# Moving the spread of the attention and FFN bias rows from the prologue into the first chunk's tile loads on the sync queue

A Trainium2 kernel in raw Bass, reviewed for correctness before it was run.

## The reference

~~~python
import numpy as np
import jax
import jax.numpy as jnp
def _softmax(x, axis=-1):
    return jax.nn.softmax(x, axis=axis)
def _gelu(x):
    return jax.nn.gelu(x, approximate=True)
def _silu(x):
    return jax.nn.silu(x)
def _sigmoid(x):
    return jax.nn.sigmoid(x)
def _layernorm(x, axis=-1, eps=1e-05):
    m = jnp.mean(x, axis=axis, keepdims=True)
    v = jnp.var(x, axis=axis, keepdims=True)
    return (x - m) / jnp.sqrt(v + eps)
def _scatter_add(tgt, idx, src, axis=0):
    return tgt.at[idx].add(src)
def _segment_sum(src, seg, n):
    return jax.ops.segment_sum(src, seg, n)
kernel_name = 'mk_hybrid_d1_jaxref_r8_16f0fa'
def setup_inputs(seed: int=0):
    np.random.seed(seed)
    _w = jnp.asarray
    def _L0_attn_a_setup():
        import jax, jax.numpy as jnp
        import numpy as np
        EPS = 1e-06
        def rmsnorm(y, w):
            return y * jax.lax.rsqrt(jnp.mean(y * y, axis=-1, keepdims=True) + EPS) * w
        def apply_rope_cumangle(z, cum_angle):
            B, T, H, N = z.shape
            zp = z.reshape(B, T, H, N // 2, 2)
            cos = jnp.cos(cum_angle)[..., None]
            sin = jnp.sin(cum_angle)[..., None]
            z0, z1 = (zp[..., 0], zp[..., 1])
            out = jnp.stack([z0 * cos - z1 * sin, z0 * sin + z1 * cos], axis=-1)
            return out.reshape(B, T, H, N)
        key = jax.random.key(seed)
        ks = jax.random.split(key, 6)
        B, T, D = (2, 128, 128)
        H, P, N = (8, 64, 128)
        d_inner = H * P
        x = jax.random.normal(ks[0], (B, T, D), dtype=jnp.float32)
        in_proj_w = jax.random.normal(ks[1], (d_inner, D), dtype=jnp.float32) * (1.0 / np.sqrt(D))
        sel_proj_w = jax.random.normal(ks[2], (2 * H * N + 3 * H, D), dtype=jnp.float32) * (1.0 / np.sqrt(D))
        out_proj_w = jax.random.normal(ks[3], (D, d_inner), dtype=jnp.float32) * (1.0 / np.sqrt(d_inner))
        A_log = jnp.log(jnp.arange(1, H + 1, dtype=jnp.float32))
        dt_bias = jax.random.normal(ks[4], (H,), dtype=jnp.float32) * 0.5
        rms_weight = jnp.ones((d_inner,), dtype=jnp.float32)
        return {'x': x, 'in_proj_w': in_proj_w, 'sel_proj_w': sel_proj_w, 'out_proj_w': out_proj_w, 'A_log': A_log, 'dt_bias': dt_bias, 'rms_weight': rms_weight}
    _L0_attn_a_in = _L0_attn_a_setup()
    def _L0_attn_b_setup():
        import jax, jax.numpy as jnp
        import numpy as np
        NUM_HEADS = 16
        CHUNK_SIZE = 64
        NEG_INF = -1000000000.0
        def chunk_mask(seq_len, chunk_size):
            idx = jnp.arange(seq_len)
            cid = idx // chunk_size
            future = idx[None, :] > idx[:, None]
            diff_chunk = cid[None, :] != cid[:, None]
            return future & diff_chunk
        key = jax.random.key(seed)
        k1, k2, k3 = jax.random.split(key, 3)
        S, B, E = (256, 2, 128)
        x = jax.random.normal(k1, (S, B, E), dtype=jnp.float32)
        in_proj_w = jax.random.normal(k2, (3 * E, E), dtype=jnp.float32) * E ** (-0.5)
        in_proj_b = jnp.zeros((3 * E,), dtype=jnp.float32)
        out_proj_w = jax.random.normal(k3, (E, E), dtype=jnp.float32) * E ** (-0.5)
        out_proj_b = jnp.zeros((E,), dtype=jnp.float32)
        return {'x': x, 'in_proj_w': in_proj_w, 'in_proj_b': in_proj_b, 'out_proj_w': out_proj_w, 'out_proj_b': out_proj_b}
    _L0_attn_b_in = _L0_attn_b_setup()
    def _L0_ffn_setup():
        import jax, jax.numpy as jnp
        import numpy as np
        THRESH_FACTOR = 0.7
        def ternary_quantize(w):
            delta = THRESH_FACTOR * jnp.mean(jnp.abs(w))
            return jnp.where(w > delta, 1.0, jnp.where(w < -delta, -1.0, 0.0)).astype(w.dtype)
        key = jax.random.key(seed)
        k1, k2, k3 = jax.random.split(key, 3)
        B, S, D_IN, D_OUT = (8, 512, 128, 128)
        inp = {'input': jax.random.normal(k1, (B, S, D_IN), dtype=jnp.float32), 'weight': jax.random.normal(k2, (D_OUT, D_IN), dtype=jnp.float32) * (1.0 / np.sqrt(D_IN)), 'alpha': jnp.ones((1,), dtype=jnp.float32), 'bias': jax.random.normal(k3, (D_OUT,), dtype=jnp.float32) * (1.0 / np.sqrt(D_IN))}
        return inp
    _L0_ffn_in = _L0_ffn_setup()
    _d = {'L0_attn_a_x': _L0_attn_a_in['x'], 'L0_attn_a_in_proj_w': _L0_attn_a_in['in_proj_w'], 'L0_attn_a_sel_proj_w': _L0_attn_a_in['sel_proj_w'], 'L0_attn_a_out_proj_w': _L0_attn_a_in['out_proj_w'], 'L0_attn_a_A_log': _L0_attn_a_in['A_log'], 'L0_attn_a_dt_bias': _L0_attn_a_in['dt_bias'], 'L0_attn_a_rms_weight': _L0_attn_a_in['rms_weight'], 'L0_attn_b_in_proj_w': _L0_attn_b_in['in_proj_w'], 'L0_attn_b_in_proj_b': _L0_attn_b_in['in_proj_b'], 'L0_attn_b_out_proj_w': _L0_attn_b_in['out_proj_w'], 'L0_attn_b_out_proj_b': _L0_attn_b_in['out_proj_b'], 'L0_ffn_weight': _L0_ffn_in['weight'], 'L0_ffn_alpha': _L0_ffn_in['alpha'], 'L0_ffn_bias': _L0_ffn_in['bias']}
    _x0 = _d['L0_attn_a_x']
    _d['L0_attn_a_x'] = jax.random.normal(jax.random.fold_in(jax.random.key(seed), 1), (8, 512, 128), dtype=_x0.dtype)
    del _x0
    return _d
def reference(L0_attn_a_x, L0_attn_a_in_proj_w, L0_attn_a_sel_proj_w, L0_attn_a_out_proj_w, L0_attn_a_A_log, L0_attn_a_dt_bias, L0_attn_a_rms_weight, L0_attn_b_in_proj_w, L0_attn_b_in_proj_b, L0_attn_b_out_proj_w, L0_attn_b_out_proj_b, L0_ffn_weight, L0_ffn_alpha, L0_ffn_bias):
    def _L0_attn_a_ref(x, in_proj_w, sel_proj_w, out_proj_w, A_log, dt_bias, rms_weight):
        import jax, jax.numpy as jnp
        import numpy as np
        EPS = 1e-06
        def rmsnorm(y, w):
            return y * jax.lax.rsqrt(jnp.mean(y * y, axis=-1, keepdims=True) + EPS) * w
        def apply_rope_cumangle(z, cum_angle):
            B, T, H, N = z.shape
            zp = z.reshape(B, T, H, N // 2, 2)
            cos = jnp.cos(cum_angle)[..., None]
            sin = jnp.sin(cum_angle)[..., None]
            z0, z1 = (zp[..., 0], zp[..., 1])
            out = jnp.stack([z0 * cos - z1 * sin, z0 * sin + z1 * cos], axis=-1)
            return out.reshape(B, T, H, N)
        B, T, D = x.shape
        H = A_log.shape[0]
        d_inner = in_proj_w.shape[0]
        P = d_inner // H
        N = (sel_proj_w.shape[0] - 3 * H) // (2 * H)
        u = (x @ in_proj_w.T).reshape(B, T, H, P)
        sel = x @ sel_proj_w.T
        B_proj = sel[..., :H * N].reshape(B, T, H, N)
        C_proj = sel[..., H * N:2 * H * N].reshape(B, T, H, N)
        scal = sel[..., 2 * H * N:].reshape(B, T, 3, H)
        dt = jax.nn.softplus(scal[:, :, 0] + dt_bias)
        lam = jax.nn.sigmoid(scal[:, :, 1])
        theta = scal[:, :, 2]
        cum_angle = jnp.cumsum(dt * theta, axis=1)
        B_proj = apply_rope_cumangle(B_proj, cum_angle)
        C_proj = apply_rope_cumangle(C_proj, cum_angle)
        A_neg = -jnp.exp(A_log)
        def step(carry, inp):
            h, Bx_prev = carry
            u_t, dt_t, lam_t, Bp_t, Cp_t = inp
            alpha = jnp.exp(dt_t * A_neg)
            beta = (1.0 - lam_t) * dt_t * alpha
            gamma = lam_t * dt_t
            Bx_t = u_t[:, :, :, None] * Bp_t[:, :, None, :]
            h = alpha[:, :, None, None] * h + beta[:, :, None, None] * Bx_prev + gamma[:, :, None, None] * Bx_t
            y_t = jnp.einsum('bhpn,bhn->bhp', h, Cp_t)
            return ((h, Bx_t), y_t)
        h0 = jnp.zeros((B, H, P, N), x.dtype)
        xs = (jnp.moveaxis(u, 1, 0), jnp.moveaxis(dt, 1, 0), jnp.moveaxis(lam, 1, 0), jnp.moveaxis(B_proj, 1, 0), jnp.moveaxis(C_proj, 1, 0))
        _, ys = jax.lax.scan(step, (h0, jnp.zeros_like(h0)), xs)
        y = jnp.moveaxis(ys, 0, 1).reshape(B, T, H * P)
        y = rmsnorm(y, rms_weight)
        return y @ out_proj_w.T
    def _L0_attn_b_ref(x, in_proj_w, in_proj_b, out_proj_w, out_proj_b):
        import jax, jax.numpy as jnp
        import numpy as np
        NUM_HEADS = 16
        CHUNK_SIZE = 64
        NEG_INF = -1000000000.0
        def chunk_mask(seq_len, chunk_size):
            idx = jnp.arange(seq_len)
            cid = idx // chunk_size
            future = idx[None, :] > idx[:, None]
            diff_chunk = cid[None, :] != cid[:, None]
            return future & diff_chunk
        S, B, E = x.shape
        H = NUM_HEADS
        D = E // H
        qkv = x @ in_proj_w.T + in_proj_b
        q, k, v = jnp.split(qkv, 3, axis=-1)
        q = q.reshape(S, B, H, D)
        k = k.reshape(S, B, H, D)
        v = v.reshape(S, B, H, D)
        scale = 1.0 / jnp.sqrt(jnp.asarray(D, dtype=x.dtype))
        scores = jnp.einsum('sbhd,tbhd->bhst', q * scale, k)
        mask = chunk_mask(S, CHUNK_SIZE)
        scores = jnp.where(mask[None, None, :, :], NEG_INF, scores)
        attn = jax.nn.softmax(scores, axis=-1)
        out = jnp.einsum('bhst,tbhd->sbhd', attn, v).reshape(S, B, E)
        return out @ out_proj_w.T + out_proj_b
    def _L0_ffn_ref(input, weight, alpha, bias):
        import jax, jax.numpy as jnp
        import numpy as np
        THRESH_FACTOR = 0.7
        def ternary_quantize(w):
            delta = THRESH_FACTOR * jnp.mean(jnp.abs(w))
            return jnp.where(w > delta, 1.0, jnp.where(w < -delta, -1.0, 0.0)).astype(w.dtype)
        w_ternary = ternary_quantize(weight)
        w_eff = w_ternary * alpha
        out = jnp.einsum('bsd,od->bso', input, w_eff) + bias
        return out
    x = L0_attn_a_x
    x = x + _L0_attn_a_ref(_layernorm(x, axis=-1), L0_attn_a_in_proj_w, L0_attn_a_sel_proj_w, L0_attn_a_out_proj_w, L0_attn_a_A_log, L0_attn_a_dt_bias, L0_attn_a_rms_weight)
    x = x + _L0_ffn_ref(_layernorm(x, axis=-1), L0_ffn_weight, L0_ffn_alpha, L0_ffn_bias)
    x = x + _L0_attn_b_ref(_layernorm(x, axis=-1), L0_attn_b_in_proj_w, L0_attn_b_in_proj_b, L0_attn_b_out_proj_w, L0_attn_b_out_proj_b)
    x = x + _L0_ffn_ref(_layernorm(x, axis=-1), L0_ffn_weight, L0_ffn_alpha, L0_ffn_bias)
    return x
_drawn_inputs = setup_inputs
def setup_inputs(seed=0):
    import zlib
    import numpy as np
    out = dict(_drawn_inputs(seed))
    spreads = {'L0_attn_a_rms_weight': (1.0, 0.2),
     'L0_attn_b_in_proj_b': (0.0, 0.615),
     'L0_attn_b_out_proj_b': (0.0, 0.8)}
    factors = {'L0_ffn_bias': 3.977}
    for name, (base, spread) in spreads.items():
        noise = np.random.default_rng([zlib.crc32(name.encode()), seed]).standard_normal(out[name].shape)
        drawn = base * np.exp(spread * noise) if base else spread * noise
        out[name] = jnp.asarray(drawn.astype(out[name].dtype))
    for name, factor in factors.items():
        out[name] = (out[name] * factor).astype(out[name].dtype)
    return out
~~~

## The kernel before

This version passed the check below.

Parts that the change does not touch are left out, as marked.

~~~python
from contextlib import ExitStack
import numpy as np
import concourse.bass as bass
from concourse import mybir
F32 = mybir.dt.float32
ALU = mybir.AluOpType
ACT = mybir.ActivationFunctionType
AX = mybir.AxisListType
BF16 = mybir.dt.bfloat16
F32R = mybir.dt.float32r
P = 128
NB = 8
NC = 4
NT = NB * NC
H = 8
HH = 4
N = 128
PD = 64
D = 128
UNITS = 2 * NB
AH = 16
AD = D // AH
BIAS_Q, BIAS_KV, BIAS_F, BIAS_O = 0, 4 * D, 8 * D, 12 * D
BIAS = 16 * D
SC = 48
COS, SIN, BAND, SW, CD = 0, 8, 16, 32, 40
EPS_LN, EPS_RMS = 1e-5, 1e-6
TERNARY = 0.7
TWO_PI = 2.0 * np.pi
ROUND = 1.5 * 2.0 ** 23
WARM_STATS, WARM_NORM, WARM_SCALARS, WARM_ANGLE, WARM_LAST = 4, 1, 4, 2, 2
USES = [[("T", g), ("F", g), ("T", 2 + g), ("KV", 2 * g), ("KV", 2 * g + 1), ("Q", g),
         ("T", 4 + g), ("O", g), ("T", 6 + g), ("F", 2 + g)] for g in range(2)]
VSTEPS = ["stats0", "var0", "stats1", "var1", "max", "sub", "sum", "rec", "onorm", "stats2", "var2"]
GSTEPS = ["ms", "rr"] + [f"{n}{k}" for k in range(3) for n in ("ve", "nm", "rs", "sh")]
XSTEPS = ["x1", "ffn0", "attn", "ffn1"]
PLACE = {"rr:0": 10.583, "load:0": 12.708, "x1:0": 14.425, "var0:0": 14.875, "rs0:0": 15.333, "xn0:0": 15.647,
# ... lines 38 to 54 left out
ENDING = {f"{n}{m}" for m in range(2 * NB) for n in ("prod", "red")}
# ... lines 56 to 86 left out
FIRST_INTER = UNITS - 1
LEAD = 2
# ... lines 89 to 101 left out
def numbered(steps):
    return {name: at + 1 for at, name in enumerate(steps) if name is not None}
PA = numbered(["scal_w"] + [n for c in range(NC) for n in (("xn", c, 0), ("T", c, 0), ("T", c, 1))] +
              [("W", 0), ("W", 2), "a", "abs", ("W", 1), "es", "ez", "lz", "alpha", ("W", 3), "w_out", ("W", 4), "dec", "cd", "suf",
               "rows_a", "rows", "mean", "sin", "packed", ("W", 6), ("W", 7)])
PV = numbered(["even", ("bn", 0), ("aggr", 0), ("bn", 1), ("aggr", 1), ("xn", 0, 1), ("bn", 2), ("aggr", 2), ("xn", 1, 1),
# ... lines 108 to 111 left out
PP = numbered(["scal_w"] + [n for c in range(NC) for n in ([("T", c, 0), ("T", c, 1)] + ([("W", 0), ("W", 2)] if c == NC - 1 else []) +
                                                           [("scal", c, 0), ("scal", c, 1)])] +
              [("W", g) for g in (1, 3, 5, 4)] + ["phi", "cums", "rows", "shifts", ("W", 6), ("W", 7)])
PG = numbered([n for c in range(NC) for n in (("ve", c), ("mean", c), ("rs", c), ("sh", c))] +
              ["rms", "above", "below", "tern"])
TV = numbered([("q", 0), ("q", 1), ("s", 0), ("q", 2), ("s", 1), ("s", 2), ("s", 3), ("max", 0), ("sub", 0), ("q", 4), ("s", 4),
# ... lines 118 to 122 left out
TA = numbered([("qc", 0), "V", ("qc", 1), ("e", 0), ("acc", 0), ("acc", 1), ("e", 1), ("acc", 2), ("acc", 3)] +
              [("t", p) for p in range(4)])
TP = numbered([("acc", 0), ("acc", 1), ("O", 0), ("O", 1), ("acc", 2), ("acc", 3), ("O", 2), ("O", 3), ("t", 0), ("t", 1), ("F", 0), ("F", 1),
               ("t", 2), ("t", 3), ("F", 2), ("F", 3)])
TG = numbered([("q", 3), ("q", 7), ("v", 2), ("v", 3), ("ve", 0), ("rs", 0), ("ve", 1), ("rs", 1), ("v", 4),
# ... lines 128 to 132 left out
def hybrid_block(nc, x, in_w, sel_w, out_w, a_log, dt_bias, rms_w, qkv_w, qkv_b, ob_w, ob_b, f_w, f_alpha, f_b, out):
    ctx = ExitStack()
    with ctx:
        def sb(name, shape):
            return ctx.enter_context(nc.sbuf_tensor(name, shape, F32))
        def sem(name):
            return ctx.enter_context(nc.semaphore(name))
# ... lines 140 to 144 left out
        alpha_rows = nc.dram_tensor("alpha_rows", [NT * H, P], F32, kind="Internal").ap()
        xT_rows = nc.dram_tensor("xT_rows", [NT, D, P], F32, kind="Internal").ap()
        decay_rows = nc.dram_tensor("decay_rows", [NT * H, P], F32, kind="Internal").ap()
# ... lines 148 to 155 left out
        bandm = sb("bandm", [P, P])
        even = sb("even", [P, 2])
        mhalf = sb("mhalf", [P, NB])
        zeros = sb("zeros", [P, P])
        w_sel_hi = ctx.enter_context(nc.sbuf_tensor("w_sel_hi", [P, 2 * H * N], F32R))
        w_sel_lo = ctx.enter_context(nc.sbuf_tensor("w_sel_lo", [P, 2 * H * N], F32R))
        w_in_hi = ctx.enter_context(nc.sbuf_tensor("w_in_hi", [P, H * PD], F32R))
        w_in_lo = ctx.enter_context(nc.sbuf_tensor("w_in_lo", [P, H * PD], F32R))
        w_scal = sb("w_scal", [P, P])
        w_out = sb("w_out", [P, 4, D])
        w_qkv = sb("w_qkv", [P, 3 * D])
        w_of = sb("w_of", [P, 2, D])
        bias3 = ctx.enter_context(nc.sbuf_tensor("bias3", [3, BIAS], BF16))
        ones3 = ctx.enter_context(nc.sbuf_tensor("ones3", [3, P], BF16))
        rms_c = sb("rms_c", [P, 4])
        dtb = sb("dtb", [P, H])
        alog = sb("alog", [P, H])
        a_pos = sb("a_pos", [P, H])
        alpha_c = sb("alpha_c", [P, 1])
        turned = sb("turned", [P, NT * P])
        xnT = turned[:].rearrange("p (j t) -> p j t", t=P)
        scal = sb("scal", [P, NT, 24])
        packed = sb("packed", [P, NT, SC])
        small = sb("small", [P, 24, NT * H])
        stats4 = sb("stats4", [P, NC, NB, 6])
        mv4 = sb("mv4", [P, NC, NB, 2])
        rstd4 = sb("rstd4", [P, NC, NB])
        shift4 = sb("shift4", [P, NC, NB])
        rows_sb = sb("rows_sb", [P, 2, 2, P])
        fsm = sb("fsm", [P, 4])
        area = sb("area", [P, 9216])
        x_all = area[:, 0:4096].rearrange("p (j d) -> p j d", d=D)
        sel_raw = area[:, 4096:6144].rearrange("p (r d) -> p r d", d=D)
        scal_raw = area[:, 6144:6272]
        in_raw = area[:, 6272:6784].rearrange("p (r d) -> p r d", d=D)
        out_raw = area[:, 6784:7296]
        qkv_raw = area[:, 7296:7680].rearrange("p (r d) -> p r d", d=D)
        ob_raw = area[:, 7680:7808]
        f_raw = area[:, 7808:7936]
        f_abs = area[:, 7936:8064]
        f_lo = area[:, 8064:8192]
        f_tern = area[:, 8192:8320]
        ks = area[:, 0:1024].rearrange("p (s e) -> p s e", s=NB)
        vals = area[:, 2048:3072].rearrange("p (e r) -> p e r", r=NB)
        vals_last = area[:, 2048:3072].rearrange("p (r e) -> p r e", r=NB)
        xres = area[:, 3072:4096].rearrange("p (s d) -> p s d", s=NB)
        xn = area[:, 4096:5120].rearrange("p (s d) -> p s d", s=NB)
        xnT_f = area[:, 5120:6144].rearrange("p (s d) -> p s d", s=NB)
        prod = area[:, 6144:8192].rearrange("p (k e) -> p k e", k=2)
        att = area[:, 8192:9216]
        att_s = att.rearrange("p (s h r) -> p s h r", s=NB, r=NB)
        amax = sb("amax", [P, NB, AH])
        asum = sb("asum", [P, NB, AH])
        rr_f = sb("rr_f", [P, NB])
        stats_f = sb("stats_f", [P, NB, 6])
        mv_f = sb("mv_f", [P, NB, 2])
        carrier = sb("carrier", [P, 1])
        eps_ln = sb("eps_ln", [P, NB])
        eps_rms = sb("eps_rms", [P, NB])
        rs_f = sb("rs_f", [P, NB])
        sh_f = sb("sh_f", [P, NB])
        def two(name, cols):
            t = sb(name, [P, 2, cols])
            return [t[:, 0], t[:, 1]]
        xt = two("xt", P)
        xt_hi_both = ctx.enter_context(nc.sbuf_tensor("xt_hi", [P, 2, P], F32R))
        xt_lo_both = ctx.enter_context(nc.sbuf_tensor("xt_lo", [P, 2, P], F32R))
        xt_hi, xt_lo = [xt_hi_both[:, k] for k in range(2)], [xt_lo_both[:, k] for k in range(2)]
        sct = two("sct", SC)
        arow = two("arow", H * P)
        drow = two("drow", 4 * P)
        bc, bs, cc_, cs = ([turned[:, 1024 * m + 512 * k:1024 * m + 512 * k + 512] for k in range(2)] for m in range(4))
        bn, cn = two("bn", HH * N), two("cn", HH * N)
        bT_both, cT_both = sb("bT", [P, 2, HH * P]), sb("cT", [P, 2, HH * P])
        bT, cT = [bT_both[:, k] for k in range(2)], [cT_both[:, k] for k in range(2)]
        band, lmat, mmat = two("band", HH * P), two("lmat", HH * P), two("mmat", HH * P)
        u_nat = two("u_nat", H * PD)
        wu = two("wu", HH * PD)
        yinter = sb("yinter", [P, 2 * P])
        yT_both = sb("yT", [P, 8 * P])
        yT = [yT_both[:, 0:4 * P], yT_both[:, 4 * P:8 * P]]
        ysq = sb("ysq", [P, 4 * P])
        ysum = sb("ysum", [P, P])
        state = sb("state", [P, NB, H * PD])
        xn_pro = [t[:].rearrange("p a (b d) -> p (a b) d", d=D) for t in (bT_both, cT_both)]
        bias_row, bias_mid = ysq[0:5, 0:D], ysq[0:5, D:2 * D]
        bias_parts = [yT_both[0:5, D * k:D * k + D // 2].bitcast(BF16) for k in range(3)]
        oraw = sb("oraw", [P, NB, 132])
        q_last = sb("q_last", [P, 2, D])
        w_last = sb("w_last", [P, 3, AH * NB])
        wide = [turned[:, 1024 * k:1024 * k + 1024] for k in range(4)] + [prod[:, 0], prod[:, 1]] + arow
        ps = ctx.enter_context(nc.psum_tensor("ps", [P, 8, 512], F32))
        BK_B, BK_C, BK_T, BK_G, BK_Y, BK_F0, BK_M, BK_F1 = range(8)
        BK_F = (BK_F0, BK_F1)
        ld_x = [sem(f"ld_x{c}") for c in range(NC)]
        ld_scal, ld_sel, ld_w, ld_small = sem("ld_scal"), sem("ld_sel"), sem("ld_w"), sem("ld_small")
        ld_bias, bias_in, bias_split = sem("ld_bias"), sem("bias_in"), sem("bias_split")
        consts = sem("consts")
        pv, pg, pa, pp = sem("pro_vector"), sem("pro_gpsimd"), sem("pro_scalar"), sem("pro_tensor")
        rows_stored = sem("rows_stored")
        xT_first, xT_stored, xh_act, xl_dve = sem("xT_first"), sem("xT_stored"), sem("xh_act"), sem("xl_dve")
        packed_done = sem("packed_done")
        xt_in, sct_in = [sem("xt_in0"), sem("xt_in1")], [sem("sct_in0"), sem("sct_in1")]
        arow_in, drow_in = [sem("arow_in0"), sem("arow_in1")], [sem("drow_in0"), sem("drow_in1")]
        b_pe, c_pe, u_pe, tb_pe, tc_pe, g_pe = (sem(n) for n in ("b_pe", "c_pe", "u_pe", "tb_pe", "tc_pe", "g_pe"))
        y_pe, s_pe, o_pe = sem("y_pe"), sem("s_pe"), sem("o_pe")
        l_dve, m_dve, yi_dve, y_dve = (sem(n) for n in ("l_dve", "m_dve", "yi_dve", "y_dve"))
        s_dve, q_dve, o_dve = (sem(n) for n in ("s_dve", "q_dve", "o_dve"))
        bs_act, c_act, bT_act, cT_act, u_act, ysq_act = (sem(n) for n in ("bs_act", "c_act", "bT_act", "cT_act", "u_act", "ysq_act"))
        band_pool, bn_pool, cn_pool, wu_pool = sem("band_pool"), sem("bn_pool"), sem("cn_pool"), sem("wu_pool")
        f_red, f_prod = sem("f_red"), sem("f_prod")
        fx_in, rows_free, f_pe, f_q, f_T, f_x, f_exp, f_v, f_g, f_n = ([sem(f"{n}{g}") for g in range(2)] for n in (
            "fx_in", "rows_free", "f_pe", "f_q", "f_T", "f_x", "f_exp", "f_v", "f_g", "f_n"))
        tv, ta, tp, tg, out_done = (sem(n) for n in ("end_vector", "end_scalar", "end_tensor", "end_gpsimd", "out_done"))
        block = ctx.enter_context(nc.Block())
        def bank(k):
            return ps[:, k, :]
        def half(g):
            return slice(4 * g, 4 * g + 4)
        def pair(p):
            return slice(2 * p, 2 * p + 2)
        bank_of = [7, 3, 0, 2, 7, 4, 7, 3]
        scal_bank = [(3, 4), (5, 6)]
        (Z, AZ, EZ, LZ, RZ, DT, ES, LAM, OM, GAM, DEL, V, NLA, ALPHA, BETA, SPARE, PHI, R1, R2, DEC, SUF, G1, DIF, TMP) = (
            small[:, k, :] for k in range(24))
        def tiles(a):
            return a.rearrange("p (j h) -> p j h", h=H)
        @block.sync
        def _(sp):
            sp.dma_start(scal_raw, sel_w[2 * H * N + 3 * H - P:2 * H * N + 3 * H, :]).then_inc(ld_scal, 16)
            for c in range(NC):
                sp.dma_start(x_all[:, NB * c:NB * (c + 1), :], x_rows[c]).then_inc(ld_x[c], 16)
            def spread(v, n):
                return v.unsqueeze(0).broadcast_to([P, n])
            smalls = [(dtb[:], spread(dt_bias, H)), (alog[:], spread(a_log, H)),
                      (alpha_c[:], spread(f_alpha, 1))]
            for dst, src in smalls:
                sp.dma_start(dst, src).then_inc(ld_small, 16)
            with nc.allow_non_contiguous_dma("four columns of weights"):
                sp.dma_start(rms_c[:], rms_w.rearrange("(j p) -> p j", p=P)).then_inc(ld_small, 16)
            sp.dma_start(bias_row[0:3], qkv_b.rearrange("(r d) -> r d", d=D)).then_inc(ld_bias, 16)
            sp.dma_start(bias_row[3:4], f_b.unsqueeze(0)).then_inc(ld_bias, 16)
            sp.dma_start(bias_row[4:5], ob_b.unsqueeze(0)).then_inc(ld_bias, 16)
            for j in range(2):
                sp.dma_start(sel_raw[N // 2 * j:N // 2 * (j + 1)],
                             sel_w[0:2 * H * N, :].rearrange("(r p j) d -> j p r d", j=2, p=N // 2)[j]).then_inc(ld_sel, 16)
            for dst, src in [(in_raw, in_w.rearrange("(r p) d -> p r d", p=P)), (out_raw, out_w),
                             (qkv_raw, qkv_w.rearrange("(r p) d -> p r d", p=P)), (ob_raw, ob_w), (f_raw, f_w)]:
                sp.dma_start(dst, src).then_inc(ld_w, 16)
            def store_turned(c):
                sp.wait_ge(pa, PA["T", c, 1])
                sp.dma_start(xT_rows[NB * c:NB * (c + 1)].rearrange("j d t -> d j t"),
                             xnT[:, NB * c:NB * (c + 1), :]).then_inc(xT_stored if c else xT_first, 16)
            store_turned(0)
            store_turned(1)
            sp.wait_ge(xT_first, 16)
            for b in range(2):
                sp.dma_start(xt[b], xT_rows[b]).then_inc(xt_in[b], 16)
            store_turned(2)
            store_turned(3)
            sp.wait_ge(bias_split, 5)
            for k, part in enumerate(bias_parts):
                for at, n, j, row in ((BIAS_Q, 1, 0, 0), (BIAS_KV, 2, 0, 1), (BIAS_KV, 2, 1, 2), (BIAS_F, 1, 0, 3), (BIAS_O, 1, 0, 4)):
                    sp.dma_start(bias3[k:k + 1, at:at + 4 * D].rearrange("o (r n d) -> o r n d", n=n, d=D)[:, :, j],
                                 part[row:row + 1].unsqueeze(1).broadcast_to([1, 4 // n, D])).then_inc(bias_in, 16)
            sp.wait_ge(pa, PA["rows"])
            for k in range(2):
                sp.dma_start(alpha_rows[P * k:P * (k + 1), :], rows_sb[:, 0, k, :]).then_inc(rows_stored, 16)
                sp.dma_start(decay_rows[P * k:P * (k + 1), :], rows_sb[:, 1, k, :]).then_inc(rows_stored, 16)
            def tile_loads(c, b):
                i2 = b % 2
                tile = NB * c + b
                if not (first_chunk(c) and b < 2):
                    after(sp, xl_dve, tile - 1)
                    sp.dma_start(xt[i2], xT_rows[tile]).then_inc(xt_in[i2], 16)
                after(sp, l_dve, 2 * (tile - 2) + 2)
                sp.dma_start(arow[i2], alpha_of_tile[tile].unsqueeze(0)
                             .broadcast_to([P, H * P])).then_inc(arow_in[i2], 16)
                after(sp, y_dve, 2 * (tile - 2) + 2)
                if has_state(c, 2 * (b - 2)):
                    after(sp, s_dve, 2 * (tile - 2) + 2)
                if not first_chunk(c) or b == NB - 1:
                    sp.dma_start(sct[i2], packed[:, tile, :]).then_inc(sct_in[i2], 16)
                rows = decay_of_tile[tile]
                for k in range(2):
                    sp.dma_start(drow[i2][64 * k:64 * k + 64].rearrange("p (r t) -> p r t", t=P),
                                 rows[k].unsqueeze(0).broadcast_to([64, 4, P])).then_inc(drow_in[i2], 16)
            sp.wait_ge(xT_stored, 16 * (NC - 1))
            sp.wait_ge(rows_stored, 64)
            for b in range(NB):
                if b == NB - 1:
                    sp.wait_ge(pv, PV["packed"])
                    sp.wait_ge(pa, PA["packed"])
                tile_loads(0, b)
            with sp.Fori(1, NC - 1) as c:
                for b in range(NB):
                    tile_loads(c, b)
            for b in range(NB):
                tile_loads(NC - 1, b)
            for p in range(4):
                sp.wait_ge(tv, TV["af", p])
                sp.dma_start(out_rows[NC - 1][:, pair(p)], xres[:, pair(p)]).then_inc(out_done, 16)
            sp.wait_ge(out_done, 64)
        def f_alone(use, c):
            name = use[0] + str(use[1])
            return isinstance(c, int) and c == NC - 1 and PLACE[name] >= UNITS
        def f_bank(use, c):
            g = half_of(use)
            if use[0] == "T" or not f_alone(use, c):
                return bank(BK_F[g])
            return bank([(BK_B, BK_C), (BK_G, BK_Y)][g][use[1] % 2 if use[0] == "KV" else 0])
        def q_bank(g):
            return bank(BK_F[g])
        def by_row(a):
            return a.rearrange("p (r e) -> p r e", r=NB)
        def scalars(c, k):
            return packed[:, k // 2] if first_chunk(c) else sct[(k // 2) % 2]
        def scalars_ready(eng, c, k):
            if not first_chunk(c):
                eng.wait_ge(sct_in[(k // 2) % 2], 16 * (NB // 2 * (c - 1) + k // 4 + 1 + (k // 2) % 2))
        def query_of(row):
            return row.unsqueeze(1).broadcast_to([P, NB, D])
        def weights_of(row):
            return row.unsqueeze(2).broadcast_to([P, NB * AH, AD])
        w_bank = [bank(BK_M), bank(BK_T)]
        acc_bank = [bank(BK_B), bank(BK_G), bank(BK_B), bank(BK_G)]
        o_bank = [bank(BK_C), bank(BK_Y), bank(BK_C), bank(BK_Y)]
        ffn_bank = [bank(BK_F0), bank(BK_M), bank(BK_F1), bank(BK_T)]
        @block.gpsimd
        def _(pool):
            def select(t, src, base, mult, step, op, fill):
                return pool.affine_select(out=t, in_=src, compare_op=op, fill=fill, base=base,
                                          pattern=[[step, P]], channel_multiplier=mult)
            pool.memset(zeros[:], 0.0)
            pool.memset(ones[:], 1.0)
            pool.memset(eps_ln[:], EPS_LN)
            pool.memset(eps_rms[:], H * PD * EPS_RMS)
            pool.memset(mhalf[:], -0.5).then_inc(consts, 1)
            pool.wait_ge(consts, 1)
            select(ident[:], zeros[:], 0, 1, -1, ALU.not_equal, 1.0).then_inc(consts, 1)
            select(upto[:], ones[:], 0, -1, 1, ALU.is_ge, 0.0)
            select(later[:], ones[:], 0, 1, -1, ALU.is_gt, 0.0)
            select(shift[:], zeros[:], -1, 1, -1, ALU.not_equal, 1.0)
            select(carry[:], zeros[:], P - 1, P, -1, ALU.not_equal, 1.0)
            pool.wait_ge(consts, 2)
            select(bandm[:], ident[:], 1, 1, -1, ALU.not_equal, 1.0).then_inc(consts, 1)
            for g in range(2):
                pool.memset(state[:, 4 * g:4 * g + 4], 0.0)
            count = 0
            def start_tick(ins, name):
                nonlocal count
                count += 1
                ins.then_inc(pg, 1)
                assert PG[name] == count, (name, count)
            for c in range(NC):
                pool.wait_ge(pv, PV["aggr", c])
                start_tick(pool.tensor_scalar(rstd4[:, c], mv4[:, c, :, 1], 1.0, EPS_LN, ALU.mult, ALU.add), ("ve", c))
                start_tick(pool.tensor_scalar(shift4[:, c], mv4[:, c, :, 0], -1.0, None, ALU.mult), ("mean", c))
                pool.wait_ge(pg, PG["ve", c])
                start_tick(pool.tensor_tensor(rstd4[:, c], rstd4[:, c], mhalf[:], ALU.pow), ("rs", c))
                pool.wait_ge(pg, PG["rs", c])
                start_tick(pool.tensor_tensor(shift4[:, c], shift4[:, c], rstd4[:, c], ALU.mult), ("sh", c))
            pool.wait_ge(pp, PP["T", NC - 1, 1])
            for g in range(2):
                pool.memset(ones3[:, P // 2 * g:P // 2 * (g + 1)], 1.0).then_inc(rows_free[g], 16)
            pool.wait_ge(ld_small, 64)
            start_tick(pool.tensor_scalar(rms_c[:], rms_c[:], float(np.sqrt(H * PD)), None, ALU.mult), "rms")
            pool.wait_ge(ld_bias, 48)
            pool.tensor_copy(bias_parts[0], bias_row).then_inc(bias_split, 1)
            pool.wait_ge(bias_split, 1)
            pool.tensor_tensor(bias_mid, bias_row, bias_parts[0], ALU.subtract).then_inc(bias_split, 1)
            pool.wait_ge(bias_split, 2)
            pool.tensor_copy(bias_parts[1], bias_mid).then_inc(bias_split, 1)
            pool.wait_ge(bias_split, 3)
            pool.tensor_tensor(bias_row, bias_mid, bias_parts[1], ALU.subtract).then_inc(bias_split, 1)
            pool.wait_ge(bias_split, 4)
            pool.tensor_copy(bias_parts[2], bias_row).then_inc(bias_split, 1)
            pool.wait_ge(xh_act, 1)
            pool.tensor_tensor(xt_lo[0], xt[0], xt_hi[0].bitcast(F32), ALU.subtract).then_inc(xl_dve, 1)
            pool.wait_ge(pa, PA["mean"])
            start_tick(pool.tensor_scalar(f_abs, f_raw, fsm[:, 1:2], alpha_c[:, 0:1], ALU.is_gt, ALU.mult), "above")
            start_tick(pool.tensor_scalar(f_lo, f_raw, fsm[:, 2:3], alpha_c[:, 0:1], ALU.is_lt, ALU.mult), "below")
            pool.wait_ge(pg, PG["below"])
            start_tick(pool.tensor_tensor(f_tern, f_abs, f_lo, ALU.subtract), "tern")
            def rotate(dst, by_cos, by_sin):
                out, zc, zs = (a.rearrange("p (h j n) -> p j h n", h=HH, j=2) for a in (dst, by_cos, by_sin))
                pool.tensor_tensor(out[:, 0], zc[:, 0], zs[:, 1], ALU.subtract)
                return pool.tensor_tensor(out[:, 1], zc[:, 1], zs[:, 0], ALU.add)
            def add_b(c, k):
                h, n = k % 2, UNITS * c + k
                pool.wait_ge(bs_act, n + 1)
                after(pool, tb_pe, n - 1)
                if has_state(c, k - 2):
                    after(pool, s_pe, n - 1)
                rotate(bn[h], bc[h], bs[h]).then_inc(bn_pool, 1)
            def band_of(c, k):
                h, i2, n = k % 2, (k // 2) % 2, UNITS * c + k
                if first_chunk(c):
                    pool.wait_ge(pv, PV["band"])
                scalars_ready(pool, c, k)
                after(pool, l_dve, n - 1)
                mask = bandm[:].rearrange("p (a k) -> p a k", k=2).unsqueeze(1).broadcast_to([P, HH, P // 2, 2])
                vals = scalars(c, k)[:, BAND + 2 * HH * h:BAND + 2 * HH * (h + 1)].rearrange("p (h k) -> p h k", k=2)
                pool.tensor_tensor(band[h].rearrange("p (h a k) -> p h a k", h=HH, k=2), mask,
                                  vals.unsqueeze(2).broadcast_to([P, HH, P // 2, 2]), ALU.mult).then_inc(band_pool, 1)
            def add_c(c, k):
                h, n = k % 2, UNITS * c + k
                pool.wait_ge(c_act, n + 1)
                after(pool, tc_pe, n - 1)
                rotate(cn[h], cc_[h], cs[h]).then_inc(cn_pool, 1)
            def weigh_u(c, k):
                h, i2, n = k % 2, (k // 2) % 2, UNITS * c + k
                pool.wait_ge(u_act, NB * c + k // 2 + 1)
                after(pool, s_pe, n - 1)
                if first_chunk(c):
                    pool.wait_ge(pv, PV["packed"])
                elif k < 0:
                    scalars_ready(pool, c, k)
                w = scalars(c, k)[:, SW + HH * h:SW + HH * h + HH].unsqueeze(2).broadcast_to([P, HH, PD])
                pool.tensor_tensor(wu[h].rearrange("p (h q) -> p h q", q=PD),
                                   u_nat[i2][:, HH * PD * h:HH * PD * (h + 1)].rearrange("p (h q) -> p h q", q=PD),
                                   w, ALU.mult).then_inc(wu_pool, 1)
            def rms_root(c, g):
                rr = rr_f[:, half(g)]
                pool.wait_ge(o_dve, NB * c + 4 * g + 4)
                pool.tensor_tensor(rr, oraw[:, half(g), D], eps_rms[:, half(g)], ALU.add).then_inc(f_g[g], 1)
                pool.wait_ge(f_g[g], g_step("ms", c))
                pool.tensor_tensor(rr, rr, mhalf[:, half(g)], ALU.pow).then_inc(f_g[g], 1)
            def ln_root(c, k, g):
                rs = rs_f[:, half(g)]
                pool.wait_ge(f_v[g], v_step(f"var{k}", c))
                pool.tensor_tensor(rs, mv_f[:, half(g), 1], eps_ln[:, half(g)], ALU.add).then_inc(f_g[g], 1)
                pool.tensor_scalar(sh_f[:, half(g)], mv_f[:, half(g), 0], -1.0, 0.0, ALU.mult, ALU.add).then_inc(f_g[g], 1)
                pool.wait_ge(f_g[g], g_step(f"ve{k}", c))
                pool.tensor_tensor(rs, rs, mhalf[:, half(g)], ALU.pow).then_inc(f_g[g], 1)
                pool.wait_ge(f_g[g], g_step(f"rs{k}", c))
                pool.tensor_tensor(sh_f[:, half(g)], sh_f[:, half(g)], rs, ALU.mult).then_inc(f_g[g], 1)
            pieces = []
            for g in range(2):
                place(pieces, f"rr:{g}", lambda c, g=g: rms_root(c, g))
                for k in range(3):
                    place(pieces, f"rs{k}:{g}", lambda c, k=k, g=g: ln_root(c, k, g))
            def step(c, k, pieces, first=False, last=False):
                ok = present(first, last)
                if k % 2 == 0:
                    if ok(k - 1) and has_state(c, k - 1):
                        weigh_u(c, k - 1)
                    at_span(pieces, c, k, 0, 0.25, first)
                    if ok(k, 1):
                        add_c(c, k)
                    at_span(pieces, c, k, 0.25, 0.417, first)
                    if ok(k) and has_state(c, k):
                        weigh_u(c, k)
                    at_span(pieces, c, k, 0.417, 0.75, first)
                    if ok(k + 1, 1):
# ... lines 511 to 559 left out
        def _(act):
# ... lines 561 to 626 left out
            def u_out(c, k):
# ... lines 628 to 632 left out
                evac(u_nat[i2], bank(BK_M)).then_inc(u_act, 1)
            def b_turn(c, k, part):
                h, i2, n = k % 2, (k // 2) % 2, UNITS * c + k
                if part == 0:
                    act.wait_ge(b_pe, n + 1)
                    if not first_chunk(c):
                        scalars_ready(act, c, k)
                    after(act, bn_pool, n - 1)
                for q in (2 * part, 2 * part + 1):
                    for dst, at in ((bc, COS), (bs, SIN)):
                        last = act.activation(dst[h][:, N * q:N * q + N], bank(BK_B)[:, N * q:N * q + N], ACT.Copy,
                                              scale=scalars(c, k)[:, at + HH * h + q:at + HH * h + q + 1])
                if part == 1:
                    last.then_inc(bs_act, 1)
            def c_turn(c, k, part):
                h, i2, n = k % 2, (k // 2) % 2, UNITS * c + k
                if part == 0:
                    act.wait_ge(c_pe, n + 1)
                    if not first_chunk(c):
                        scalars_ready(act, c, k)
                    after(act, cn_pool, n - 1)
                for q in (2 * part, 2 * part + 1):
                    for dst, at in ((cc_, COS), (cs, SIN)):
                        last = act.activation(dst[h][:, N * q:N * q + N], bank(BK_C)[:, N * q:N * q + N], ACT.Copy,
                                              scale=scalars(c, k)[:, at + HH * h + q:at + HH * h + q + 1])
                if part == 1:
                    last.then_inc(c_act, 1)
            def bT_out(c, k):
# ... lines 661 to 806 left out
        def _(dve):
# ... lines 808 to 861 left out
            dve.wait_ge(pv, PV["scal", NC - 1, 1])
            per_head = dtb[:].unsqueeze(1).broadcast_to([P, NT, H])
            tick(dve.tensor_tensor(tiles(Z), scal[:, :, 0:8], per_head, ALU.add), None, True)
            tick(dve.scalar_tensor_tensor(AZ, Z, -1.0, Z, ALU.mult, ALU.max), "az")
# ... lines 866 to 873 left out
            dve.wait_ge(pa, PA["a"])
            per_head = a_pos[:].unsqueeze(1).broadcast_to([P, NT, H])
            tick(dve.scalar_tensor_tensor(tiles(NLA), tiles(DT), -1.0, per_head, ALU.mult, ALU.mult), "nla")
            tick(dve.tensor_scalar(OM, LAM, -1.0, 1.0, ALU.mult, ALU.add))
# ... lines 878 to 981 left out
            def f_product(c, m):
# ... lines 983 to 985 left out
                if m % NB < 4:
                    for part in range(2):
                        dve.wait_ge(f_q[part], 2 * c + 2)
                    dve.wait_ge(f_pe[g], use_done(("Q", g), c))
                    dve.tensor_tensor(prod[:, m % 2].rearrange("p (r e) -> p r e", r=NB),
                                      q_bank(g)[:, D * q:D * q + D].unsqueeze(1).broadcast_to([P, NB, D]), ks,
                                      ALU.mult).then_inc(f_prod, 1)
                else:
                    dve.wait_ge(f_exp[g], c + 1)
                    weights = q_bank(g)[:, AH * NB * q:AH * NB * (q + 1)].rearrange("p (h r) -> p h r", r=NB)
                    dve.tensor_tensor(prod[:, m % 2].rearrange("p (h d r) -> p h d r", r=NB, d=AD),
                                      weights.unsqueeze(2).broadcast_to([P, AH, AD, NB]),
                                      vals.rearrange("p (h d) r -> p h d r", d=AD), ALU.mult).then_inc(f_prod, 1)
            def f_reduce(c, m):
# ... lines 1000 to 1008 left out
            def f_softmax(c, g):
# ... lines 1010 to 1012 left out
                dve.wait_ge(f_v[g], v_step("max", c))
                dve.tensor_tensor(rows, rows, amax[:, half(g)].unsqueeze(3).broadcast_to([P, 4, AH, NB]), ALU.subtract).then_inc(f_v[g], 1)
            def f_norms(c, g):
                dve.wait_ge(f_exp[g], c + 1)
# ... lines 1017 to 1019 left out
            def f_onorm(c, g):
                dve.wait_ge(f_red, 2 * NB * c + NB * g + NB)
                dve.wait_ge(f_v[g], v_step("rec", c))
                rows = xn[:, half(g)].rearrange("p s (h d) -> p (s h) d", d=AD)
                dve.tensor_tensor(rows, rows, asum[:, half(g)].rearrange("p s h -> p (s h)").unsqueeze(2).broadcast_to([P, 4 * AH, AD]),
                                  ALU.mult).then_inc(f_v[g], 1)
            pieces = []
# ... lines 1027 to 1092 left out
            def shift_of(g):
# ... lines 1094 to 1096 left out
                dve.wait_ge(tv, TV["max", g])
                end_tick(dve.tensor_tensor(rows, rows, amax[:, half(g)].unsqueeze(3).broadcast_to([P, 4, AH, NB]), ALU.subtract), ("sub", g))
            def weights_into(dst, g, at, n):
                rows = q_bank(g)[:, AH * NB * at:AH * NB * (at + n)].rearrange("p (s h r) -> p s h r", s=n, r=NB)
                return dve.tensor_tensor(dst.rearrange("p s (r h) -> p s h r", r=NB), rows,
                                         asum[:, 4 * g + at:4 * g + at + n].unsqueeze(3).broadcast_to([P, n, AH, NB]), ALU.mult)
            def weights(g):
                dve.wait_ge(ta, TA["e", g])
# ... lines 1105 to 1115 left out
            def values_of(s):
                dve.wait_ge(tv, TV["w", s // 4])
                row = w_bank[s // 4][:, AH * NB * (s % 4):AH * NB * (s % 4 + 1)]
                end_tick(dve.tensor_tensor(wide[s].rearrange("p (x d) -> p x d", d=AD), weights_of(row),
                                           vals_last.rearrange("p r (h d) -> p (r h) d", d=AD), ALU.mult), ("v", s))
            def fold(s, n, before, name):
# ... lines 1122 to 1188 left out
        def _(pe):
# ... lines 1190 to 1195 left out
            def turn(k, src, into=0):
                for q, s in enumerate(src):
                    last = pe.transpose(bank(k)[:, into + P * q:into + P * q + P], s, ident[:])
                return last
# ... lines 1200 to 1464 left out
            def operands_ready():
                pe.wait_ge(bias_in, 240)
                pe.wait_ge(pa, PA["W", 7])
            run_chunks(pe, step, pieces, operands_ready)
# ... lines 1469 to 1530 left out
_INS = ["L0_attn_a_x", "L0_attn_a_in_proj_w", "L0_attn_a_sel_proj_w", "L0_attn_a_out_proj_w", "L0_attn_a_A_log",
        "L0_attn_a_dt_bias", "L0_attn_a_rms_weight", "L0_attn_b_in_proj_w", "L0_attn_b_in_proj_b",
        "L0_attn_b_out_proj_w", "L0_attn_b_out_proj_b", "L0_ffn_weight", "L0_ffn_alpha", "L0_ffn_bias"]
def kernel(**inputs):
# ... lines 1535 to 1538 left out
    for name in _INS:
        a = np.ascontiguousarray(inputs[name])
        arrays[f"in_{name}_dram"] = a
        args.append(nc.dram_tensor(f"in_{name}_dram", a.shape, mybir.dt.from_np(a.dtype), kind="ExternalInput").ap())
    args.append(nc.dram_tensor("out_dram", arrays["in_L0_attn_a_x_dram"].shape, F32, kind="ExternalOutput").ap())
# ... lines 1544 to 1547 left out
~~~

## The change

The fifteen small DMAs that copy the three-way bf16 split of the biases into `bias3` used to be issued ahead of the `alpha_rows` and `decay_rows` stores. They delayed the first tile loads on the sync engine. The change wraps them in `spread_bias(k)` and issues five after each of tile loads 2, 3 and 4 of chunk 0, where the sync engine would otherwise wait for slots. The stores and first loads can then start sooner, while the biases are still meant to arrive before the projection and FFN matmuls read them.

~~~diff
--- before.py
+++ after.py
@@ -312,13 +312,13 @@
             for b in range(2):
                 sp.dma_start(xt[b], xT_rows[b]).then_inc(xt_in[b], 16)
             store_turned(2)
             store_turned(3)
-            sp.wait_ge(bias_split, 5)
-            for k, part in enumerate(bias_parts):
+            def spread_bias(k):
+                sp.wait_ge(bias_split, 5)
                 for at, n, j, row in ((BIAS_Q, 1, 0, 0), (BIAS_KV, 2, 0, 1), (BIAS_KV, 2, 1, 2), (BIAS_F, 1, 0, 3), (BIAS_O, 1, 0, 4)):
                     sp.dma_start(bias3[k:k + 1, at:at + 4 * D].rearrange("o (r n d) -> o r n d", n=n, d=D)[:, :, j],
-                                 part[row:row + 1].unsqueeze(1).broadcast_to([1, 4 // n, D])).then_inc(bias_in, 16)
+                                 bias_parts[k][row:row + 1].unsqueeze(1).broadcast_to([1, 4 // n, D])).then_inc(bias_in, 16)
             sp.wait_ge(pa, PA["rows"])
             for k in range(2):
                 sp.dma_start(alpha_rows[P * k:P * (k + 1), :], rows_sb[:, 0, k, :]).then_inc(rows_stored, 16)
                 sp.dma_start(decay_rows[P * k:P * (k + 1), :], rows_sb[:, 1, k, :]).then_inc(rows_stored, 16)
@@ -346,8 +346,10 @@
                 if b == NB - 1:
                     sp.wait_ge(pv, PV["packed"])
                     sp.wait_ge(pa, PA["packed"])
                 tile_loads(0, b)
+                if 2 <= b < 5:
+                    spread_bias(b - 2)
             with sp.Fori(1, NC - 1) as c:
                 for b in range(NB):
                     tile_loads(c, b)
             for b in range(NB):
~~~

## The check

The check is the build for the chip, then a run in the instruction-level simulator with its race detector on. The run must end, and the outputs must be finite and agree with the reference within bounds. The ways it can end:

A. it passes
B. a data race: two accesses to the same memory (SBUF, PSUM or DRAM) that nothing orders, a PSUM bank conflict among them
C. a semaphore race: a wait that different increments can meet, or an increment or clear that is not ordered with a wait and can change what the wait sees
D. deadlock or hang: instructions wait on each other for ever, whether the build finds the cycle, the simulator stops, or the run times out
E. NaN or inf turns up in an output or on the way
F. wrong values: finite, but they differ from the reference by more than the check allows
G. a read of memory that was never written or still holds another tile's data, or an access out of bounds
H. the build refuses the kernel: no space, an operand or instruction that the hardware rules do not allow, or a check of the builder such as low-precision accumulation
I. the chip stops the program with an error

## The review, before the run

**Source of the moved DMAs (least trusted).** The split biases do not have storage of their own: `bias_parts = [yT_both[0:5, D * k:D * k + D // 2].bitcast(BF16) for k in range(3)]`. In fp32 columns the parts are 0–63, 128–191 and 256–319. All three lie in `yT[0] = yT_both[:, 0:4 * P]`, the y buffer of the main loop. By the shapes, one tile fills four blocks of P columns, two per unit. Tile 0 therefore overwrites parts 0 and 1 in unit 0 and part 2 in unit 1. The DMAs must read the parts before the first y write.

**What the sync engine waits for first.** `spread_bias(0)` follows `tile_loads(0, 2)`. With tile = 2 that call does `after(sp, l_dve, 2 * (tile - 2) + 2)`, so l_dve >= 2. It then does `after(sp, y_dve, 2 * (tile - 2) + 2)`, so y_dve >= 2, and where there is state, s_dve >= 2. The first bias DMA is thus issued only after both y units of tile 0 are finished. `spread_bias(1)` needs y_dve >= 4 and `spread_bias(2)` needs y_dve >= 6.

**What the consumers wait for.** PE has `pe.wait_ge(bias_in, 240)` in `operands_ready`. The count is right: 3 parts × 5 DMAs × 16 = 240. The old code passed the race detector with DMA reads of `yT[0]` followed by VectorE writes of it. Nothing on sync waits for `bias_in`. Some path from `bias_in` to the first y write must therefore exist, either `operands_ready` running before unit 0's y matmul or a wait in the elided vector lines.

DMA queue order is a poor substitute. The Trainium skill's DMA page says completion is not FIFO per issuing engine, and the code itself keeps a semaphore per slot (`xt_in`, `arow_in`, `drow_in`). Given such a path, the change closes a cycle:
- sync waits for y_dve >= 2 before it issues any bias DMA;
- y_dve cannot count before `bias_in` reaches 240;
- `bias_in` is still 0.

PE, VectorE and sync then stop for good, and the other engines follow.

**If no such path exists.** This holds if `operands_ready` runs only after chunk 0 and queue order satisfied the detector. Sync then reads `yT[0]` after tile 0 has overwritten it, so `bias3` receives y bits viewed as bf16. Tile 2 (units 4 and 5) writes the same columns again, and nothing orders unit 4's write after the DMA reads of part 1. Its `arow` load was issued before the spread, and no y write would be waiting for `bias_in`. That is an unordered read and write, with wrong or even non-finite biases behind it. No arrangement of the elided lines keeps the parts intact until b = 2.

**Pool side, safe.** `sp.wait_ge(bias_split, 5)` still precedes every read, and the value stays at 5 for all three calls. The scratch in `ysq` is last read by Pool before its main-loop work, in program order.

**Destination, safe.** `bias3` rows k are disjoint per part, and the column patterns are unchanged. Only PE reads them, after 240.

**Row stores and loads, safe.** The `rows_stored` wait of 64 matches four stores. `xT_stored` at 48 matches three stores. `xt_in`, `arow_in`, `sct_in` and `drow_in` counts are untouched.

**Loop trips, safe.** `2 <= b < 5` is in the unrolled chunk 0 only, so each part is spread exactly once and the `Fori` body gains nothing.

**Build, safe.** Shapes, dtypes and access patterns are those of the old DMAs, and `bias_parts[k]` is `part`. The closure is defined before its use.

**Numerics, safe in themselves.** The three-way split is unchanged. Only the time of the read differs.

The remaining doubt is which failure shows first. That depends on where `run_chunks` calls its callback and on how the vector engine was held back before.

Chances: A 3%, B 22%, C 1%, D 61%, E 3%, F 8%, G 1%, H 1%, I 0%.

Forecast: D.

## The result

The version produced NaN or inf.

~~~text
NonfiniteError: yT has 4 nan elements, 0.78125%
~~~

## The repair

A later version passed the same check. Against the failing version:

~~~diff
--- before.py
+++ after.py
@@ -233,19 +233,19 @@
         wu = two("wu", HH * PD)
         yinter = sb("yinter", [P, 2 * P])
         yT_both = sb("yT", [P, 8 * P])
         yT = [yT_both[:, 0:4 * P], yT_both[:, 4 * P:8 * P]]
         ysq = sb("ysq", [P, 4 * P])
         ysum = sb("ysum", [P, P])
         state = sb("state", [P, NB, H * PD])
         xn_pro = [t[:].rearrange("p a (b d) -> p (a b) d", d=D) for t in (bT_both, cT_both)]
         bias_row, bias_mid = ysq[0:5, 0:D], ysq[0:5, D:2 * D]
-        bias_parts = [yT_both[0:5, D * k:D * k + D // 2].bitcast(BF16) for k in range(3)]
+        bias_parts = [area[0:5, D * k:D * k + D // 2].bitcast(BF16) for k in range(3)]
         oraw = sb("oraw", [P, NB, 132])
         q_last = sb("q_last", [P, 2, D])
         w_last = sb("w_last", [P, 3, AH * NB])
         wide = [turned[:, 1024 * k:1024 * k + 1024] for k in range(4)] + [prod[:, 0], prod[:, 1]] + arow
         ps = ctx.enter_context(nc.psum_tensor("ps", [P, 8, 512], F32))
         BK_B, BK_C, BK_T, BK_G, BK_Y, BK_F0, BK_M, BK_F1 = range(8)
         BK_F = (BK_F0, BK_F1)
         ld_x = [sem(f"ld_x{c}") for c in range(NC)]
         ld_scal, ld_sel, ld_w, ld_small = sem("ld_scal"), sem("ld_sel"), sem("ld_w"), sem("ld_small")
~~~

## Why

**The fault.** The split biases live in the buffer for y: `bias_parts = [yT_both[0:5, D * k:D * k + D // 2].bitcast(BF16) for k in range(3)]`. These are partitions 0–4 and fp32 columns 0–63, 128–191 and 256–319, all inside `yT[0] = yT_both[:, 0:4 * P]`. They hold biases only until the main loop writes its first y there.

The change issues the reads after that point. `spread_bias(b - 2)` follows `tile_loads(0, b)`. For b = 2, tile is 2, and sync has already executed `after(sp, y_dve, 2 * (tile - 2) + 2)`, so both y units of tile 0 are counted. For b = 3 and b = 4 the counts are 4 and 6. The semaphore that frees the loop's row buffers, which by its name counts the y writes (those lines are left out), thus certifies that the bias rows have been overwritten. `sp.wait_ge(bias_split, 5)` was met long before and protects nothing at this point.

**The message.** It names `yT`, and 4 elements at 0.78125% means an access of 512 elements. A bias DMA with n = 1 has that size: `broadcast_to([1, 4 // n, D])` is 4 × 128. One NaN among the 128 bf16 values of a row, repeated four times, gives exactly 4. With n = 2 the access has 256 elements, so the row was 0, 3 or 4.

A finite fp32 y gives such a NaN when it is viewed as bf16. Its high half stays finite, but its low half is mantissa bits. If those bits are spread evenly, 254 of 65,536 patterns are NaN. Fifteen rows of 64 low halves are 960 draws, about 3.7 expected NaNs. The simulator fills never-written memory with NaN, so a row of it would hold far more than one NaN value.

The write and the read are ordered, in the wrong order, so nothing about that pair is a race. The run also shows no deadlock: sync got past its y_dve wait and issued the DMA.

**The repair.** The single changed line puts the parts in `area[0:5, D * k:D * k + D // 2]`; the rest of the diff is context. The late `spread_bias` calls are not touched by this diff.

- Those columns are tiles 0–2 of `x_all`, consumed by the prologue's layernorm. Pool writes the parts only after `pool.wait_ge(pp, PP["T", NC - 1, 1])`, the last of the prologue's `T` steps on PE.
- Among the printed views, the next owner is `ks = area[:, 0:1024]`. Keys come from the KV projection, whose bias is in `bias3`. PE has `pe.wait_ge(bias_in, 240)` in `operands_ready` for it, which is met only after all fifteen DMAs have landed; where `run_chunks` calls it is not printed.

With that wait ahead of the projection, the next overwrite depends on the reads being complete, and the later version's pass is consistent with this. This cures the fault; it does not merely silence the finiteness check.

**Not settled.** Which k tripped the check is not shown. Tile 2 writes the same half of `yT` again, and no printed wait orders that write after the bias reads. Whether the race detector would have reported it is not known, since the run stopped first. How the old version satisfied the detector is not shown either.

## On a chip

Yes: a chip would copy y's bits into `bias3` as bf16 biases and carry on, giving NaN or finite wrong biases in the projections and the FFN, with no error at the copy. This rests on the code's order of waits; it was not run on a chip.

## The review in hindsight

The review named the cause under "If no such path exists": sync reads `yT[0]` after tile 0 has overwritten it. It still chose D. The step that failed is "Some path from `bias_in` to the first y write must therefore exist", inferred from the old version's clean run and from sync having no wait on `bias_in`.

The printed code offered another path. The old bias DMAs were issued before the row stores, and sync waits `rows_stored` 64 before any `tile_loads` call. The review dismissed this with "DMA queue order is a poor substitute". But the overwrite only needed the reads to be over. The Trainium skill's DMA page says that within one engine's queue, a later descriptor's completion implies earlier ones have finished reading. What the detector accepted is still not shown.

Nor does any printed use of `bias3` lie on the y path: its columns are Q, KV, F and O.

Having reached the overwritten-parts branch, it gave E only 3% and F 8%. Counting 960 low halves at about 0.4% each would have put a NaN well ahead of finite wrong values.

## What to carry to other kernels

When a read is moved later, list every owner of the bytes it reads and check whether the waits now in front of it certify that the next owner has already written. A wait that was correct for the old place, here `bias_split` at 5, says only that the data was once ready. Scratch borrowed from a loop buffer must be fully read before the loop's first write to it: check that this writer waits, directly or through others, for the reads to be complete, or move the scratch to bytes whose next writer does. fp32 bytes read as bf16 can bring NaNs from low mantissa halves, so a stale alias can appear as a non-finite value rather than a race.
